# A change to a kernel

A Trainium2 kernel in raw Bass. Each change is traced through the code before it is run; then its result is given, and at the end why.

## The inputs

From the reference program:

~~~python
kernel_name = 'mk_decoder_preln_d1_seqx_r8_d85b9a'
~~~

The reference program's inputs, by name, type and shape:

~~~text
x: float32 [16, 56, 128]
ctx_1024: float32 [16, 1500, 128]
fside_BxS2_0: float32 [16, 1500]
L0_attn_qkv_w: float32 [384, 128]
L0_attn_qkv_b: float32 [384]
L0_attn_proj_w: float32 [128, 128]
L0_attn_proj_b: float32 [128]
L0_xattn_Wq: float32 [128, 128]
L0_xattn_Wk: float32 [128, 128]
L0_xattn_Wv: float32 [128, 128]
L0_xattn_Wo: float32 [128, 128]
L0_ffn_Wg: float32 [128, 32]
L0_ffn_W1: float32 [32, 128, 64]
L0_ffn_W2: float32 [32, 64, 128]
L0_ffn_W3: float32 [32, 128, 64]
L0_ffn_Ws1: float32 [128, 128]
L0_ffn_Ws2: float32 [128, 128]
L0_ffn_Ws3: float32 [128, 128]
~~~

## The kernel

This version passes the check below. Parts that the changes do not touch are left out, as marked.

~~~python
from contextlib import ExitStack
import numpy as np
import concourse.bass as bass
from concourse import mybir
from concourse.alu_op_type import AluOpType as ALU
F32 = mybir.dt.float32
F16 = mybir.dt.float16
U32 = mybir.dt.uint32
ACT = mybir.ActivationFunctionType
AX = mybir.AxisListType
B, S, D, H = 16, 56, 128, 16
HD = D // H
NKEY, KT = 1500, 12
KP = NKEY // KT
T = B * S
TT = T // 128
G = 4
HG = H // G
BIG = 32768.0
TWO_BIGS = float(np.array([BIG, BIG], np.float16).view(np.float32)[0])
SQ = float(HD) ** 0.5
SCALE = 1.0 / SQ
VW = H * (HD + 1)
NE, TOPK, HE = 32, 4, 64
CAP = 4 * T * TOPK // NE
NP = NE // 2
NW = 4
CH = NKEY // 3
ROUNDS = 6
ND = KT // 2
MAXROW = 127
HI_ROW, LO_ROW = 3, 7
EPS = 1e-5
HALF = T // 2
NFIRST, NREST = 4, 4 * (G - 1)
PARTS = [((0, 4), (4, B)), ((0, 4), (4, B // 2), (B // 2, B))]
SELF_ROWS = 97
EARLY = 1
OUT_STEP = 13
PREP = ["K0", "K1", "K2", "V0", "V1", "V2"]
MISC = ["V0", "V1", "sel", "K0", "tr", "K1", "mt", "K2", "V2"]
SMALL = {2: "sel", 3: "tr", 4: "mt"}
LARGE = ["V0", "V1", "K0", "K1", "K2", "V2"]
TAIL = {(B - 2, "V0"): "out", (B - 2, "K1"): "norm", (B - 1, "V0"): "logits"}
OFFSET = {"K": 3, "V": 2, "s": -1, "t": -1, "m": 1}
BEFORE_LOOP = 2 * B + 1
def live(r, c):
    return not isinstance(r, int) or 0 <= 3 * r + c < B
def prep_live(r, c):
    return not isinstance(r, int) or EARLY <= 3 * r + c < B
def used(r, c, use):
    return (prep_live if use[0] in "KV" else live)(r, c + OFFSET[use[0]]) or tail(r, c, use) is not None
def tail(r, c, use):
    return TAIL.get((3 * r + c, use)) if isinstance(r, int) else None
def uses_before(r, c):
    i = 3 * r + c if isinstance(r, int) else c
    n = BEFORE_LOOP + sum(used(0, j, u) for j in range(-2, i) for u in MISC)
    return n if isinstance(r, int) else n + 3 * len(MISC) * r
def misc_index(r, c, use):
    i = 3 * r + c if isinstance(r, int) else c
    return uses_before(r, c) + [u for u in MISC if used(0, i, u)].index(use)
def batch_index(r, c, use):
    return misc_index(r, c - OFFSET[use[0]], use)
def early(r, c):
    return isinstance(r, int) and 3 * r + c < EARLY
def round_of(d):
    return (1, d + 3) if d < 3 else (2, d - 3)
def self_uses(j):
    return [u for u, lag in (("tr", 3), ("sel", 2)) if 0 <= j - lag < B] + ["out"] * (j == OUT_STEP)
def self_index(r, c, use):
    j = 2 * r + c if isinstance(r, int) else c
    n = sum(len(self_uses(k)) for k in range(j)) + self_uses(j).index(use)
    return n if isinstance(r, int) else n + 2 * 2 * r
def self_live(r, c):
    return not isinstance(r, int) or 0 <= 2 * r + c < B
def build(nc, x_d, ctx_d, bias_d, qkv_w, qkv_b, proj_w, proj_b, wq, wk, wv, wo,
          wg, w1, w2, w3, ws1, ws2, ws3, out_d):
    with ExitStack() as stack:
        sb = lambda n, s, d: stack.enter_context(nc.sbuf_tensor(n, s, d))
        sem = lambda n: stack.enter_context(nc.semaphore(n))
# ... lines 81 to 89 left out
        before = sb("before", [128, 128], F16)
# ... lines 91 to 118 left out
        xt32, yt = late[:, 0], late[:, 1]
        qsb = [sb(f"qsb{n}", [128, H, S], F16) for n in range(3)]
        ks = [sb(f"ks{n}", [128, G, NKEY], F16) for n in range(3)]
        kself = ks[2][:, :, 0:T]
# ... lines 123 to 135 left out
        fold = sb("fold", [120, S], F32)
        mrow = sb("mrow", [H, S], F16)
        mself = sb("mself", [112, B, 8], F32)
        mrow_self = sb("mrow_self", [128, 112], F16)
# ... lines 140 to 165 left out
        ps = stack.enter_context(nc.psum_tensor("ps", [128, 8, 512], F32))
# ... lines 167 to 215 left out
        misc_done = sem("misc_done")
        misc_read = sem("misc_read")
        norm_step = sem("norm_step")
        tok_ok = sem("tok_ok")
# ... lines 220 to 230 left out
        ks_ok = [sem(f"ks_ok{n}") for n in range(3)]
        mrow_in = [sem(f"mrow_in{n}") for n in range(3)]
        mx_psum = sem("mx_psum")
        mx_read = sem("mx_read")
# ... lines 235 to 260 left out
        TILES = ((0, 4), (4, TT))
        X = ((0, 512), (512, T))
        OUT_TILES = ((0, HALF // 128), (HALF // 128, TT))
        SELF_W, CROSS_W = 0, 4
        def by_group(w):
            return w.rearrange("p (g j e) -> p g j e", g=G, j=HG)
        def by_column(w):
            return w.rearrange("p (j e g) -> p g j e", j=HG, g=G)
        def split_matmul(out, a1, a2, b1, b2):
            nc.tensor.matmul(out, a1, b1, start=True, stop=False)
            nc.tensor.matmul(out, a1, b2, start=False, stop=False)
            return nc.tensor.matmul(out, a2, b1, start=False, stop=True)
        def use_filled(r, c, use):
            if early(r, c):
                return prep_psum, len(PREP) * (3 * r + c) + PREP.index(use) + 1
            return misc_done, batch_index(r, c, use) + 1
        def use_read(r, c, use):
            if early(r, c):
                return prep_read[use[0]], 3 * (3 * r + c) + int(use[1]) + 1
            return misc_read, batch_index(r, c, use) + 1
        def use_bank(r, c, use):
            return ps[:, (6, 4, 5)[int(use[1])], :] if early(r, c) else misc
        def turned(part, r, c):
            return ct_ok[part][c % 3], 16 * (r + c // 3 + 1)
        def scores_before(r, c):
            return B + 2 * KT * (3 * r + c)
        def keys_in(r, c):
            return ks_ok[c % 3], 5 * 16 * (r + c // 3 + 1)
        def queries_in(r, c):
            return qsb_ok[c % 3], 3 * 16 * (r + c // 3 + 1)
        block = stack.enter_context(nc.Block())
        @block.sync
        def _(sp):
# ... lines 294 to 307 left out
            def load_ctx(b):
                if b >= B:
                    return
                if b >= 2:
                    sp.wait_ge(ch_ok[1], b - 1)
                else:
                    sp.wait_ge(ctx_clear, 1)
                sp.dma_start(ctx[b % 2][0:KP], ctx_d[b].rearrange("(p t) d -> p t d", t=KT)
                             ).then_inc(ctx_loaded[b % 2], 16)
# ... lines 317 to 329 left out
            def query_stacks(k):
                a, z = PARTS[0][k]
                sp.wait_ge(qd_ok[k], 5)
                for g in range(G):
                    for row0, part in ((0, 0), (32, 0), (64, 1)):
                        sp.dma_start(qs[row0:row0 + 32, a:z, HG * g:HG * g + HG, :],
                                     qd[part][32 * g:32 * g + 32, a:z]).then_inc(qs_ok[k], 16)
            def bias_rows(b):
                for row, row0 in ((HI_ROW, 0), (LO_ROW, 32)):
                    sp.dma_start(ks[b % 3][row::32], brow[row0 + b:row0 + b + 1].rearrange("o (n k) -> o n k", n=1)
                                 .to_broadcast([1, HG * G, NKEY])).then_inc(ks_ok[b % 3], 16)
            def load_queries(b):
                k = 0 if b < 4 else 1 if b < B // 2 else 2
                sp.wait_ge(qd_ok[k], 10 if k < 2 else 5)
                for row, part in ((0, 0), (1, 0), (2, 1)):
                    sp.dma_start(qsb[b % 3][row::4], qd[part][:, b]).then_inc(qsb_ok[b % 3], 16)
            def key_stacks(b):
                if b < EARLY:
                    sp.wait_ge(*use_read(0, b, "K2"))
                else:
                    sp.wait_ge(k_ok, 3 * b)
                for row, part in ((0, 0), (1, 1), (2, 0)):
                    sp.dma_start(ks[b % 3][row::4], k12[:, part]).then_inc(ks_ok[b % 3], 16)
            load_ctx(0)
            load_ctx(1)
            query_stacks(0)
            query_stacks(1)
            transpose_ctx(0)
            load_ctx(2)
            sp.wait_ge(brow_ok, 1)
            sp.wait_ge(big_ok, 1)
            bias_rows(0)
            bias_rows(1)
            key_stacks(0)
            transpose_ctx(1)
            load_ctx(3)
            transpose_ctx(2)
            load_ctx(4)
            load_queries(0)
            key_stacks(1)
            load_queries(1)
            transpose_ctx(3)
            load_ctx(5)
            for i in range(B):
                if i + 2 < B:
                    sp.wait_ge(st_done, scores_before(0, i))
                    key_stacks(i + 2)
                    load_queries(i + 2)
                    bias_rows(i + 2)
                transpose_ctx(i + 4)
                load_ctx(i + 6)
                if i == B - 2:
                    break
            def load_experts(n, a, b_, c_):
                for k, w in enumerate((a, b_, c_)):
                    dst = wf[n][:, k, :]
                    sp.dma_start(dst.rearrange("p (e h) -> p e h", e=2) if k < 2 and len(w.shape) == 3 else dst, w
                                 ).then_inc(we_loaded[n], 16)
            sp.wait_ge(st_done, scores_before(0, B - 2))
            load_experts(0, ws1, ws3, ws2)
            w1v = w1.rearrange("(n e) d h -> n d e h", e=2)
            w3v = w3.rearrange("(n e) d h -> n d e h", e=2)
            w2v = w2.rearrange("(n e) h d -> n (e h) d", e=2)
            def load_pair(u, n):
                if not isinstance(u, int) or u >= NW:
                    sp.wait_ge(wh_ok, u - NW + 1)
                load_experts(n, w1v[u - 1], w3v[u - 1], w2v[u - 1])
            for u in range(1, NW):
                load_pair(u, u)
            with sp.Fori(1, NP // NW, 1) as r:
                for n in range(NW):
                    load_pair(NW * r + n, n)
            load_pair(NP, 0)
            outv = out_d.rearrange("b s d -> (b s) d").rearrange("(j p) d -> p j d", p=128)
            sp.wait_ge(res_ok, 1)
            sp.dma_start(outv[:, 0:OUT_TILES[0][1]], xs[:, 0:OUT_TILES[0][1]]).then_inc(out_ok, 16)
            sp.wait_ge(res_ok, 2)
            sp.dma_start(outv[:, OUT_TILES[1][0]:TT], xs[:, OUT_TILES[1][0]:TT]).then_inc(out_ok, 16)
            sp.wait_ge(out_ok, 32)
        @block.gpsimd
        def _(pool):
            steps = [0]
            def step(ins):
                steps[0] += 1
                ins.then_inc(const_step, 1)
                pool.wait_ge(const_step, steps[0])
            memset, select = nc.gpsimd.memset, nc.gpsimd.affine_select
            memset(mhalf[:], -0.5)
            memset(zero[:], 0.0)
            memset(grp[:], 1.0)
            step(memset(ident[:], 0.0))
            step(select(out=ident[:], in_=ident[:], compare_op=ALU.not_equal, fill=1.0, base=0,
                        pattern=[[-1, 128]], channel_multiplier=1))
            nc.gpsimd.tensor_copy(identh[:], ident[:]).then_inc(ident_ok, 1)
            step(select(out=grp[:], in_=grp[:], compare_op=ALU.is_ge, fill=0.0, base=0,
                        pattern=[[-32, G], [-HD, HG]], channel_multiplier=1))
            select(out=grp[:], in_=grp[:], compare_op=ALU.is_ge, fill=0.0, base=HD - 1,
                   pattern=[[32, G], [HD, HG]], channel_multiplier=-1).then_inc(grp_ok, 1)
            pool.wait_ge(grp_ok, 1)
            for n in range(2):
                last = memset(ctx[n][96:128], 0.0)
            last.then_inc(ctx_clear, 1)
            pool.wait_ge(ctx_clear, 1)
            def rstd_of(n, half):
                pool.wait_ge(ln_step, 3 * (2 * n + half) + 3)
                tiles = slice(*TILES[half])
                nc.gpsimd.tensor_tensor(rstd[:, tiles], veps[:, tiles], mhalf[:, tiles], ALU.pow
                                        ).then_inc(rstd_ok, 1)
            def split_first(b):
                if b >= B:
                    return
                pool.wait_ge(ctx_loaded[b % 2], 16 * (b // 2 + 1))
                if b:
                    pool.wait_ge(*turned(0, 0, b - 1))
                    pool.wait_ge(ch_ok[1], b)
                nc.gpsimd.tensor_tensor(ch[:, 0], ctx[b % 2][:], zero[:].to_broadcast([128, KT, D]), ALU.add
                                        ).then_inc(ch_ok[0], 1)
            def split_second(b):
                if b >= B:
                    return
                pool.wait_ge(ch_ok[0], b + 1)
                if b:
                    pool.wait_ge(*turned(1, 0, b - 1))
                nc.gpsimd.tensor_tensor(ch[:, 1], ctx[b % 2][:], ch[:, 0], ALU.subtract).then_inc(ch_ok[1], 1)
            def split_keys(b, j):
                if b >= B:
                    return
                cols = slice(CH * j, CH * j + CH)
                pool.wait_ge(*use_read(0, b, f"K{j}"))
                if j == 0:
                    pool.wait_ge(*keys_in(0, b - 1))
                nc.gpsimd.tensor_tensor(k12[:, 0, cols], k32[:, cols],
                                        zero[:].rearrange("p a b -> p (a b)").to_broadcast([128, CH]), ALU.add
                                        ).then_inc(k_step, 1)
                pool.wait_ge(k_step, 3 * (b - 1) + j + 1)
                nc.gpsimd.tensor_tensor(k12[:, 1, cols], k32[:, cols], k12[:, 0, cols], ALU.subtract).then_inc(k_ok, 1)
            rstd_of(0, 0)
            rstd_of(0, 1)
            pool.wait_ge(rstd_ok, 2)
            memset(ks[2][0:96, :, T:NKEY], BIG)
            step(memset(ks[2][96:128].rearrange("p g k -> p (g k)").bitcast(F32), TWO_BIGS))
            split_first(0)
            split_second(0)
            pool.wait_ge(ch_ok[1], 1)
            for n in range(2):
                memset(ks[n][:].rearrange("p g k -> p (g k)").bitcast(F32), TWO_BIGS)
            for n in range(3):
                step(memset(qsb[n][:], 0.0))
                for row, fill in ((HI_ROW, BIG), (LO_ROW, 1.0)):
                    last = select(out=qsb[n][:].rearrange("p (g h) q -> p g h q", g=G),
                                  in_=qsb[n][:].rearrange("p (g h) q -> p g h q", g=G), compare_op=ALU.not_equal,
                                  fill=fill, base=-row, pattern=[[0, G], [-32, HG], [0, S]], channel_multiplier=1)
                    if row == HI_ROW:
                        step(last)
            last.then_inc(big_ok, 1)
            pool.wait_ge(big_ok, 1)
            for n in range(3):
                last = memset(v[n][:], 1.0)
            last.then_inc(ones_ok, 1)
            split_first(1)
            split_second(1)
            step(memset(pick[:], 0.0))
            memset(ones_h[:], 1.0)
            memset(before[:], 1.0)
            memset(pairsel[:], 0.0)
            nc.gpsimd.iota(expert_no[:], pattern=[[1, NE]], base=0, channel_multiplier=0,
                           allow_small_or_imprecise_dtypes=True)
            step(select(out=pick[:], in_=pick[:], compare_op=ALU.not_equal, fill=1.0, base=0,
                        pattern=[[-9, 3], [-32, 4], [-1, 9]], channel_multiplier=1))
            select(out=before[:], in_=before[:], compare_op=ALU.is_gt, fill=0.0, base=0,
                   pattern=[[1, 128]], channel_multiplier=-1)
            for row0 in (0, 32):
                last = select(out=pairsel[:], in_=pairsel[:], compare_op=ALU.not_equal, fill=1.0, base=-row0,
                              pattern=[[-2, NP], [-1, 2], [0, HE]], channel_multiplier=1)
                if row0 == 0:
                    step(last)
            last.then_inc(const_ok, 1)
            split_first(2)
            split_second(2)
            rstd_of(1, 0)
            rstd_of(1, 1)
            for j in range(3):
                split_keys(1, j)
            split_first(3)
            split_second(3)
            for i in range(-1, B - 3):
                for j in range(3):
                    split_keys(i + 3, j)
                split_first(i + 5)
                split_second(i + 5)
            def split_experts(u, n, it):
                pool.wait_ge(we_loaded[n], 48 * (it + 1))
                if not isinstance(u, int) or u >= NW:
                    pool.wait_ge(y_done, 2 * (u - NW) + 2)
                nc.gpsimd.tensor_tensor(wh[n][:, 0], wf[n][:], zero[:].to_broadcast([128, 3, 128]), ALU.add
                                        ).then_inc(wh_step, 1)
                pool.wait_ge(wh_step, u + 1)
                nc.gpsimd.tensor_tensor(wh[n][:, 1], wf[n][:], wh[n][:, 0], ALU.subtract
                                        ).then_inc(wh_ok, 1)
            rstd_of(2, 0)
            pool.wait_ge(st_done, scores_before(0, B - 1))
            for u in range(NW):
                split_experts(u, u, 0)
            rstd_of(2, 1)
            with pool.Fori(1, NP // NW, 1) as r:
                for n in range(NW):
                    split_experts(NW * r + n, n, r)
            split_experts(NP, 0, NP // NW)
        @block.tensor
        def _(pe):
            mm, tr = nc.tensor.matmul, nc.tensor.transpose
            pe.wait_ge(ident_ok, 1)
            pe.wait_ge(w_loaded, 6 * 16)
            for half in range(2):
                for n in range(4):
                    last = tr(ps[:, half, 128 * n:128 * n + 128], wnat[:, 4 * half + n], ident[:])
                last.then_inc(wt_psum, 1)
            def transpose_norm(n, half, bank, done):
                a, z = X[half]
                pe.wait_ge(xn_ok, TT * n + z // 128)
                for j in range(a // 128, z // 128):
                    last = tr(ps[:, bank, 128 * j - a:128 * j - a + 128], xn[:, j], ident[:])
                last.then_inc(done, 1)
            def project(weight, half, bank, done):
                cols = slice(HALF * half, HALF * half + HALF)
                split_matmul(ps[:, bank, 0:HALF], wt1[:, weight], wt2[:, weight],
                             xt1[:, cols], xt2[:, cols]).then_inc(done, 1)
            def out_project(n, half, out, done):
                a, z = X[half]
                for j in range(a // 128, z // 128):
                    last = mm(out[:, 128 * j - a:128 * j - a + 128], attn[:, 128 * j:128 * j + 128],
                              wt32[:, n], start=True, stop=True)
                last.then_inc(done, 1)
            def key_project(r, c, j):
                if not early(r, c):
                    pe.wait_ge(misc_read, batch_index(r, c, f"K{j}"))
                if j == 0:
                    pe.wait_ge(*turned(0, r, c))
                    pe.wait_ge(*turned(1, r, c))
                c1, c2 = ct[c % 3][:, 0, 4 * j:4 * j + 4, 0:KP], ct[c % 3][:, 1, 4 * j:4 * j + 4, 0:KP]
                out = use_bank(r, c, f"K{j}")[:, 0:CH].rearrange("p (t k) -> p t k", t=4)
                split_matmul(out, wt1[:, CROSS_W + 1], wt2[:, CROSS_W + 1], c1, c2
                             ).then_inc(use_filled(r, c, "K0")[0], 1)
            def value_project(r, c, j):
                if early(r, c):
                    pe.wait_ge(*use_read(r, c, f"K{j}"))
                else:
                    pe.wait_ge(misc_read, batch_index(r, c, f"V{j}"))
                for t in range(4):
                    last = split_matmul(use_bank(r, c, f"V{j}")[0:KP, 128 * t:128 * t + 128],
                                        ct[c % 3][:, 0, 4 * j + t, 0:KP], ct[c % 3][:, 1, 4 * j + t, 0:KP],
                                        wt1[:, CROSS_W + 2], wt2[:, CROSS_W + 2])
                last.then_inc(use_filled(r, c, "V0")[0], 1)
            prepare = {"K": key_project, "V": value_project}
            for half in range(2):
                transpose_norm(0, half, 2 + half, xt_psum)
            pe.wait_ge(wt2_ok, 2)
            pe.wait_ge(xt2_ok, 2)
            for half in range(2):
                project(SELF_W, half, 4 + half, q_psum)
            pe.wait_ge(b_loaded, 5 * 16)
            for g in range(G):
                for k in range(3):
                    last = mm(ps[32 * k:32 * k + 32, 0, g:g + 1], ident[:, 32 * g:32 * g + 32], bq[:, 1:2],
                              start=True, stop=True)
            last.then_inc(bk_psum, 1)
            for u in range(2 * G):
                g, cols = u // 2, slice(HALF * (u % 2), HALF * (u % 2) + HALF)
                if u == 3:
                    pe.wait_ge(bk_ok, 1)
                if u >= 4:
                    pe.wait_ge(ks2_ok, u - 3)
                k1w, k2w = (wk3[:, n, g].rearrange("p a c -> p (a c)") for n in range(2))
                split_matmul(ps[0:96, (1, 6, 7, 0)[u % 4], 0:HALF], k1w, k2w, xt1[:, cols], xt2[:, cols]
                             ).then_inc(k_psum, 1)
            def self_maxima(r):
                for k in range(4):
                    b = 4 * r + k
                    if not (isinstance(r, int) and r == 0):
                        pe.wait_ge(mself_ok, b - 3)
                    for pair in range(8):
                        last = mm(ps[0:112, k, S * pair:S * pair + S],
                                  qs[0:96, bass.ds(b, 1), 2 * pair:2 * pair + 2, :].rearrange("p o h q -> p (o h q)"),
                                  kself[0:96, pair // 2, bass.ds(S * b, S)], start=True, stop=True)
                    last.then_inc(mself_psum, 1)
            pe.wait_ge(q2_ok, 2)
            pe.wait_ge(ks2_ok, 8)
            pe.wait_ge(qs_ok[0], 12 * 16)
            self_maxima(0)
            pe.wait_ge(qs_ok[1], 12 * 16)
            with pe.Fori(1, B // 4, 1) as r:
                self_maxima(r)
            pe.wait_ge(mself_ok, B)
            tr(ps[:, 0, 0:112], mself[:].rearrange("p b k -> p (b k)"), ident[0:112, 0:112]).then_inc(mselft_psum, 1)
            for use in PREP:
                prepare[use[0]](0, 0, int(use[1]))
            pe.wait_ge(mselfr_ok, 1)
            pe.wait_ge(mself_row, 16)
            pe.wait_ge(prep_read["V"], 3)
            def times_v(vt, pt, keys, first, last_):
                for quad in range(4):
                    mm(obank[32 * quad:32 * quad + 27, 0:168], vt[0:keys, 27 * quad:27 * quad + 27],
                       pt[0:keys, 168 * quad:168 * quad + 168], start=first, stop=last_, skip_group_check=True)
                for quad in range(4):
                    done = mm(obank[32 * quad:32 * quad + 9, 168:224], vt[0:keys, 108 + 9 * quad:117 + 9 * quad],
                              pt[0:keys, 672 + S * quad:672 + S * quad + S], start=False, stop=last_,
                              skip_group_check=True)
                done.then_inc(pv_done, 1)
            def pick_heads():
                for k in range(4):
                    last = mm(misc[0:S, 36 * k:36 * k + 36], osb[:, S * k:S * k + S],
                              pick[:, k % 3].rearrange("p a b -> p (a b)"), start=True, stop=True)
                last.then_inc(misc_done, 1)
            def self_step(r, c):
                j, k = 2 * r + c, c % 2
                if self_live(r, c):
# ... lines 646 to 660 left out
                if self_live(r, c - 3):
                    pe.wait_ge(misc_read, self_index(r, c, "tr"))
                    tr(misc[:, 0:128], tok[:], ident[:]).then_inc(misc_done, 1)
                if self_live(r, c - 1):
# ... lines 665 to 669 left out
                if self_live(r, c - 2):
                    pe.wait_ge(misc_read, self_index(r, c, "sel"))
                    pe.wait_ge(o_read, j - 1)
                    pick_heads()
                if isinstance(r, int) and j == OUT_STEP:
                    pe.wait_ge(misc_read, self_index(r, c, "out"))
                    out_project(0, 0, misc, misc_done)
                if isinstance(r, int) and j == OUT_STEP + 3:
# ... lines 678 to 691 left out
            def router_logits(half, bank):
                a, z = TILES[half]
                pe.wait_ge(xt1_ok, 5 + half)
                for j in range(a, z):
                    last = mm(bank[:, NE * (j - a):NE * (j - a) + NE], xt32[:, 128 * j:128 * j + 128], wg_sb[:],
                              start=True, stop=True)
                return last
            pe.wait_ge(misc_read, BEFORE_LOOP)
            out_project(0, 1, ps[:, 0], o_psum)
            def max_round(r, c, off, k):
# ... lines 702 to 706 left out
                for j in range(HG):
                    if j % 2 == 0 and not (isinstance(r, int) and b == 0 and k == 0):
                        pe.wait_ge(mx_read, 2 * (ROUNDS * b + k) - 1 + j // 2)
                    for upper in range(2):
                        g = k % 2 + 2 * upper
                        first, width = S * (HG * g + j), S if upper else 64
                        last = mm(mxb[64 * upper:64 * upper + width, j, 0:CH],
                                  qsb[n][32 * j:32 * j + 31].rearrange("p h q -> p (h q)")[:, first:first + width],
                                  ks[n][32 * j:32 * j + 31, g, cols], start=True, stop=True)
                    if j % 2:
                        last.then_inc(mx_psum, 1)
            def pv_tile(r, c, t):
                pe.wait_ge(exp_done, scores_before(r, c) + 2 * t + 2)
                if t == 0:
                    pe.wait_ge(misc_read, uses_before(r, c))
                    pe.wait_ge(o_read, B + 3 * r + c)
                times_v(v[c % 3][:, t], p[t % 4], KP, t == 0, t == KT - 1)
            def scores(r, c, s):
                if s == 0:
                    pe.wait_ge(mrow_in[c % 3], 16 * (r + c // 3 + 1))
                for half in range(2):
                    pe.wait_ge(exp_done, scores_before(r, c) + 2 * s + half - 1)
                    for g in (2 * half, 2 * half + 1):
                        last = mm(stb[half][0:KP, 224 * (g % 2):224 * (g % 2) + 224],
                                  ks[c % 3][:, g, KP * s:KP * s + KP],
                                  qsb[c % 3][:, HG * g:HG * g + HG].rearrange("p h q -> p (h q)"),
                                  start=True, stop=True)
                    last.then_inc(st_done, 1)
            def large_use(r, c, use):
                if not used(r, c, use):
                    return
                if tail(r, c, use):
                    pe.wait_ge(misc_read, misc_index(r, c, use))
                else:
                    prepare[use[0]](r, c + OFFSET[use[0]], int(use[1]))
# ... lines 742 to 747 left out
            def small_use(r, c, use):
                if not used(r, c, use):
                    return
                pe.wait_ge(misc_read, misc_index(r, c, use))
                if use == "sel":
                    pe.wait_ge(o_read, B + 3 * r + c)
                    pick_heads()
                elif use == "tr":
                    pe.wait_ge(tok_ok, 3 * r + c + 1)
                    tr(misc[:, 0:128], tok[:], ident[:]).then_inc(misc_done, 1)
                elif use == "mt":
                    pe.wait_ge(mcol_ok, 3 * r + c + 2)
                    mm(misc[0:H, 0:S], mcol[:], fold[:], start=True, stop=True).then_inc(misc_done, 1)
# ... lines 761 to 790 left out
            for c in (1, 2, 3, 4):
                iteration(4, c)
            pe.wait_ge(misc_read, misc_index(4, 4, "tr") + 1)
            pe.wait_ge(mx_read, 2 * ROUNDS * B)
            out_project(1, 1, ps[:, 3], o_psum)
            hb = [[ps[:, 3 * n + k, 0:HALF] for k in range(3)] for n in range(2)]
            yb = [ps[:, 6, 0:HALF], ps[:, 7, 0:HALF]]
            def hidden(u, n, half, part):
                cols = slice(HALF * half, HALF * half + HALF)
                if part == 0 and not (isinstance(u, int) and u == 0):
                    pe.wait_ge(u_ok, 2 * u + half - 1)
                if part == 0 and half == 0:
                    pe.wait_ge(wh_ok, u + 1)
                return split_matmul(hb[half][part], wh[n][:, 0, part], wh[n][:, 1, part], xt1[:, cols], xt2[:, cols])
            def gates(half, pr):
                return mm(hb[half][2], pairsel[:, bass.ds(pr, 1)].rearrange("p o e h -> p (o e h)"),
                          gt[:, HALF * half:HALF * half + HALF], start=True, stop=True)
            def add_ranks(half):
                for j in range(TT):
                    for k in range(TILES[half][0], min(j + 1, TILES[half][1])):
                        last = mm(ps[:, 2, NE * j:NE * j + NE], before[:] if k == j else ones_h[:], chosen_h[:, k],
                                  start=j == 0, stop=half == 1 or k == j, skip_group_check=True)
                return last
            def down(u, n, half, first=False, final=False):
                pe.wait_ge(u2_ok, 2 * u + half + 1)
                for w, uh, k in ((0, u1_sb, 0), (0, u2_sb, 1), (1, u1_sb, 2)):
                    last = mm(yb[half], wh[n][:, w, 2], uh[half], start=first and k == 0, stop=final and k == 2,
                              skip_group_check=True)
                last.then_inc(y_done, 1)
# ... lines 820 to 843 left out
            def unit(u, n):
                for half in range(2):
                    hidden(u, n, half, 0).then_inc(h1_psum, 1)
                    gates(half, u - 1)
                    hidden(u, n, half, 1).then_inc(h_psum, 1)
                    down(u - 1, (n - 1) % NW, half)
# ... lines 850 to 863 left out
        def _(act):
            A = nc.scalar.activation
# ... lines 866 to 876 left out
                A(wt1[:, 4 * half + plain.start:4 * half + 4], src[:, plain], ACT.Copy).then_inc(wt1_ok, 1)
            def norm_out(n, half, bank, done, count):
                a, z = X[half]
                act.wait_ge(done, count)
                if n == 2:
                    A(xt32[:, a:z], ps[:, bank, 0:z - a], ACT.Copy)
                A(xt1[:, a:z], ps[:, bank, 0:z - a], ACT.Copy).then_inc(xt1_ok, 1)
            def second_queries(n, k):
                a, z = PARTS[n][k]
                act.wait_ge(q2_ok, 2 * n + (2 if n == 0 or k == 2 else 1))
                if n:
                    for m in range(2):
                        act.wait_ge(qs_ok[m], 12 * 16)
                mask = blockmask if n else headmask
                for h in range(HG):
                    A(qd[1][:, a:z, h, :], q2[:].rearrange("p (b q) -> p b q", b=B)[:, a:z], ACT.Copy,
                      scale=mask[:, h:h + 1]).then_inc(qd_ok[k], 1)
            for half in range(2):
                norm_out(0, half, 2 + half, xt_psum, half + 1)
            act.wait_ge(b_loaded, 5 * 16)
            for half in range(2):
                act.wait_ge(q_psum, half + 1)
                A(q1[:, HALF * half:HALF * half + HALF], ps[:, 4 + half, 0:HALF], ACT.Identity,
                  bias=bq[:, 0:1]).then_inc(q1_ok, 1)
            act.wait_ge(mask_ok, 1)
            second_queries(0, 0)
            act.wait_ge(bk_psum, 1)
            A(bk[:], ps[0:96, 0, 0:G], ACT.Copy).then_inc(bk_ok, 1)
            act.wait_ge(bk_ok, 1)
            for u in range(2 * G):
                g, cols = u // 2, slice(HALF * (u % 2), HALF * (u % 2) + HALF)
                act.wait_ge(k_psum, u + 1)
                A(kself[0:96, g, cols], ps[0:96, (1, 6, 7, 0)[u % 4], 0:HALF], ACT.Identity,
                  bias=bk[:, g:g + 1]).then_inc(ks1_ok, 1)
            second_queries(0, 1)
            def take_keys(r, c, j):
                act.wait_ge(*use_filled(r, c, f"K{j}"))
                cols = slice(CH * j, CH * j + CH)
                if early(r, c):
                    A(k12[:, 0, cols], use_bank(r, c, f"K{j}")[:, 0:CH], ACT.Copy).then_inc(k1_ok, 1)
                    return
                if not isinstance(r, int) or 3 * r + c > EARLY:
                    act.wait_ge(k_ok, 3 * (3 * r + c - EARLY - 1) + j + 1)
                A(k32[:, cols], misc[:, 0:CH], ACT.Copy).then_inc(misc_read, 1)
            def take_values(r, c, j):
                act.wait_ge(*use_filled(r, c, f"V{j}"))
                A(v[c % 3][0:KP, 4 * j:4 * j + 4, :].rearrange("p t (h e) -> p t h e", h=H)[:, :, :, 0:HD],
                  use_bank(r, c, f"V{j}")[0:KP, :].rearrange("p (t h e) -> p t h e", t=4, h=H), ACT.Copy
                  ).then_inc(use_read(r, c, "V0")[0], 1)
            take = {"K": take_keys, "V": take_values}
            act.wait_ge(mselft_psum, 1)
            A(mrow_self[:], ps[:, 0, 0:112], ACT.Copy, scale=1.0 / BIG).then_inc(mselfr_ok, 1)
            act.wait_ge(mselfr_ok, 1)
            act.dma_start(qs[96:97].rearrange("o b (k h) q -> o (b k) (h q)", k=8), mrow_self[:]
                          ).then_inc(mself_row, 16)
            act.wait_ge(ones_ok, 1)
            act.wait_ge(brow_ok, 1)
            for use in PREP:
                take[use[0]](0, 0, int(use[1]))
            def self_step(r, c):
                j, k = 2 * r + c, c % 2
                if self_live(r, c):
                    act.wait_ge(st_done, j + 1)
                    if not (isinstance(r, int) and j < 2):
                        act.wait_ge(pv_done, j - 1)
                    A(p[k][0:S].rearrange("p (a c) -> p a c", a=2), sbank[k][0:S, :, 0:448], ACT.Exp,
                      scale=SCALE).then_inc(exp_done, 1)
                if self_live(r, c - 3):
                    act.wait_ge(misc_done, self_index(r, c, "tr") + 1)
                    A(attn[:, bass.ds(S * (j - 3), S)], misc[:, 0:S], ACT.Copy).then_inc(misc_read, 1)
                if self_live(r, c - 1):
                    act.wait_ge(pv_done, j)
                    if self_live(r, c - 2):
                        act.wait_ge(misc_done, self_index(r, c, "sel") + 1)
                    A(osb[:], obank[:, 0:224], ACT.Copy).then_inc(o_read, 1)
                if isinstance(r, int) and j == OUT_STEP + 3:
                    norm_out(1, 0, 4, xt_psum, 3)
                if isinstance(r, int) and j == OUT_STEP + 4:
                    act.wait_ge(q_psum, 3)
                    A(q1[:, 0:HALF], ps[:, 5, 0:HALF], ACT.Copy).then_inc(q1_ok, 1)
                if isinstance(r, int) and j == OUT_STEP + 5:
                    second_queries(1, 0)
                    second_queries(1, 1)
            act.wait_ge(clear_ok, 1)
            for c in (0, 1, 2):
                self_step(0, c)
            with act.Fori(0, 5, 1) as r:
                for c in (3, 4):
                    self_step(r, c)
            for c in range(3, 9):
                self_step(5, c)
            for use in ("K0", "K1", "K2"):
                take[use[0]](0, 1, int(use[1]))
            norm_out(1, 1, 1, xt_psum, 4)
            act.wait_ge(pv_done, B)
            def exponential(r, c, s, half):
                tile = B + KT * (3 * r + c) + s
                act.wait_ge(st_done, scores_before(r, c) + 2 * s + half + 1)
                if half == 0:
                    act.wait_ge(pv_done, tile - 3)
                A(p[s % 4][0:KP, 448 * half:448 * half + 448], stb[half][0:KP, 0:448], ACT.Exp, scale=SCALE
                  ).then_inc(exp_done, 1)
            def iteration(r, c):
                i = 3 * r + c
                for d in range(ND):
                    use = SMALL.get(d)
                    if use and used(r, c, use):
                        act.wait_ge(misc_done, misc_index(r, c, use) + 1)
                        if use == "sel":
                            act.wait_ge(tok_ok, 3 * r + c)
                            A(heads[:], misc[0:S, 0:144], ACT.Copy).then_inc(misc_read, 1)
                        if use == "tr":
                            A(attn[:, bass.ds(S * (i - 1), S)], misc[:, 0:S], ACT.Copy).then_inc(misc_read, 1)
                        if use == "mt":
                            A(mrow[:], misc[0:H, 0:S], ACT.Copy, scale=1.0 / BIG).then_inc(misc_read, 1)
                            act.wait_ge(misc_read, misc_index(r, c, use) + 1)
                            act.dma_start(qsb[(c + 1) % 3][MAXROW:MAXROW + 1], mrow[:]
                                          ).then_inc(mrow_in[(c + 1) % 3], 16)
                    if live(r, c):
                        exponential(r, c, 2 * d, 0)
                        exponential(r, c, 2 * d, 1)
                    use = LARGE[d]
                    if used(r, c, use):
                        if tail(r, c, use) == "norm":
                            norm_out(2, 0, 6, misc_done, misc_index(r, c, use) + 1)
                        elif not tail(r, c, use):
                            take[use[0]](r, c + OFFSET[use[0]], int(use[1]))
                    if live(r, c):
                        exponential(r, c, 2 * d + 1, 0)
                        exponential(r, c, 2 * d + 1, 1)
                    if d == 0 and live(r, c - 1):
                        act.wait_ge(pv_done, B + KT * i)
                        A(osb[:], obank[:, 0:224], ACT.Copy).then_inc(o_read, 1)
                    if d == 1 and isinstance(r, int) and i == B - 1:
                        act.wait_ge(misc_read, misc_index(r, c, "V0") + 1)
                        A(prob[:, 0:4], logit[:, 0:4], ACT.Exp).then_inc(rt_exp, 1)
            act.wait_ge(q_psum, 4)
            A(q1[:, HALF:T], ps[:, 0, 0:HALF], ACT.Copy).then_inc(q1_ok, 1)
            iteration(0, -1)
            second_queries(1, 2)
            iteration(0, 0)
            with act.Fori(0, 4, 1) as r:
                for c in (1, 2, 3):
                    iteration(r, c)
            for c in (1, 2, 3, 4):
                iteration(4, c)
            norm_out(2, 1, 4, xt_psum, 5)
            act.wait_ge(rt_step, 12)
            A(prob[:, 4:TT], logit[:, 4:TT], ACT.Exp).then_inc(rt_exp, 1)
            def silu(u, half):
                step = 2 * u + half
                act.wait_ge(h1_psum, step + 1)
                if not (isinstance(u, int) and u == 0):
                    act.wait_ge(u_ok, step - 1)
                A(act_sb[half], ps[:, 3 * half, 0:HALF], ACT.Silu).then_inc(silu_ok, 1)
            def first_part(u, half):
                step = 2 * u + half
                act.wait_ge(u_ok, step + 1)
                if not (isinstance(u, int) and step < 2):
                    act.wait_ge(y_done, step - 1)
                A(u1_sb[half], u_sb[half], ACT.Copy).then_inc(u1_ok, 1)
            silu(0, 0)
            silu(0, 1)
            first_part(0, 0)
            first_part(0, 1)
            silu(1, 0)
            silu(1, 1)
            first_part(1, 0)
            with act.Fori(2, NP + 1, 1) as u:
                silu(u, 0)
                first_part(u - 1, 1)
                silu(u, 1)
                first_part(u, 0)
            first_part(NP, 1)
            for half in range(2):
                act.wait_ge(y_done, 2 * NP + 1 + half)
                A(yt[:, HALF * half:HALF * half + HALF], ps[:, 6 + half, 0:HALF], ACT.Copy).then_inc(yt_ok, 1)
        @block.vector
        def _(dve):
            V = nc.vector
            def norm_stats(n, half):
                tiles, before = range(*TILES[half]), 3 * (2 * n + half)
                for j in tiles:
                    last = V.bn_stats(stats[:, j], xs[:, j])
                last.then_inc(ln_step, 1)
                dve.wait_ge(ln_step, before + 1)
                for j in tiles:
                    last = V.bn_aggr(mv[:, j], stats[:, j])
                last.then_inc(ln_step, 1)
                dve.wait_ge(ln_step, before + 2)
                V.tensor_scalar_add(veps[:, tiles.start:tiles.stop], mv[:, tiles.start:tiles.stop, 1], EPS
                                    ).then_inc(ln_step, 1)
            def norm_apply(n, half):
                dve.wait_ge(rstd_ok, 2 * n + half + 1)
                for j in range(*TILES[half]):
                    V.tensor_scalar(xn[:, j], xs[:, j], mv[:, j, 0:1], rstd[:, j:j + 1],
                                    ALU.subtract, ALU.mult).then_inc(xn_ok, 1)
            def norm_out(n, half, bank, done):
                a, z = X[half]
                dve.wait_ge(xt1_ok, 2 * n + half + 1)
                V.tensor_tensor(xt2[:, a:z], ps[:, bank, 0:z - a], xt1[:, a:z], ALU.subtract).then_inc(done, 1)
            def first_queries(n, k):
                a, z = PARTS[n][k]
                dve.wait_ge(q1_ok, 2 * n + (2 if n == 0 or k == 2 else 1))
                if n:
                    for m in range(2):
                        dve.wait_ge(qs_ok[m], 12 * 16)
                shape = [128, z - a, HG, S]
                mask = blockmask if n else headmask
                V.tensor_tensor(qd[0][:, a:z],
                                q1[:].rearrange("p (b o q) -> p b o q", b=B, o=1)[:, a:z].to_broadcast(shape),
                                mask[:].rearrange("p (a h b) -> p a h b", a=1, b=1).to_broadcast(shape),
                                ALU.mult).then_inc(qd_ok[k], 1)
            def add_to_x(tiles, bank, done):
                a, z = tiles
                V.tensor_tensor(xs[:, a:z], xs[:, a:z],
                                bank[:, 0:128 * (z - a)].rearrange("p (j d) -> p j d", d=D), ALU.add
                                ).then_inc(done, 1)
            dve.wait_ge(x_loaded, 16)
            for half in range(2):
                norm_stats(0, half)
            for half in range(2):
                norm_apply(0, half)
            dve.wait_ge(grp_ok, 1)
            V.tensor_reduce(blockmask[:], grp[:], axis=AX.X, op=ALU.add)
            V.tensor_reduce(headmask[:], grp[:].rearrange("p g h -> p h g"), axis=AX.X, op=ALU.add).then_inc(mask_ok, 1)
            for half in range(2):
                dve.wait_ge(wt1_ok, half + 1)
                if half == 0:
                    V.tensor_tensor(wk3[:, 1], ps[:, 0, 128:256].rearrange("p (g a c) -> p g a c", g=G, a=1)
                                    .to_broadcast([128, G, 3, 32]), wk3[:, 0], ALU.subtract)
                src, plain = ps[:, half, :].rearrange("p (n e) -> p n e", n=4), slice(2 * half, 4)
                if half:
# ... lines 1110 to 1138 left out
            def take_keys(j):
                dve.wait_ge(k1_ok, j + 1)
                V.tensor_tensor(k12[:, 1, CH * j:CH * j + CH], use_bank(0, 0, f"K{j}")[:, 0:CH],
                                k12[:, 0, CH * j:CH * j + CH], ALU.subtract).then_inc(prep_read["K"], 1)
            def self_maxima(r):
                for k in range(4):
                    b = 4 * r + k
                    dve.wait_ge(mself_psum, b + 1)
                    V.tensor_reduce(mself[:, bass.ds(b, 1), :].rearrange("p o k -> p (o k)"),
                                    ps[0:112, k, 0:8 * S].rearrange("p (k s) -> p k s", k=8),
                                    axis=AX.X, op=ALU.max, negate=True).then_inc(mself_ok, 1)
# ... lines 1150 to 1161 left out
            def normalize(batches, src, done):
                part = src[0:S, 0:144].rearrange("p (k a e) -> p k a e", k=4, a=4)
                V.reciprocal(rec[:], part[:, :, :, HD]).then_inc(norm_step, 1)
                dve.wait_ge(norm_step, batches + 1)
                V.tensor_tensor(tok[0:S, 0:96].rearrange("p (a k e) -> p k a e", a=4, k=3), part[:, 0:3, :, 0:HD],
                                rec[:, 0:3, :].rearrange("p k (a o) -> p k a o", o=1).to_broadcast([S, 3, 4, HD]),
                                ALU.mult)
                V.tensor_tensor(tok[0:S, 96:128].rearrange("p (a e) -> p a e", a=4), part[:, 3, :, 0:HD],
                                rec[:, 3, :].rearrange("p (a o) -> p a o", o=1).to_broadcast([S, 4, HD]),
                                ALU.mult).then_inc(done, 1)
            def self_step(r, c):
# ... lines 1173 to 1180 left out
                if self_live(r, c - 2):
                    dve.wait_ge(misc_done, self_index(r, c, "sel") + 1)
                    normalize(j - 2, misc, misc_read)
                if isinstance(r, int) and j == OUT_STEP:
                    dve.wait_ge(xb_ok, 1)
                    dve.wait_ge(misc_done, self_index(r, c, "out") + 1)
                    add_to_x(TILES[0], misc, misc_read)
                    dve.wait_ge(misc_read, self_index(r, c, "out") + 1)
                    norm_stats(1, 0)
                if isinstance(r, int) and j == OUT_STEP + 1:
# ... lines 1191 to 1213 left out
            def step(ins):
                steps[0] += 1
                ins.then_inc(rt_step, 1)
                dve.wait_ge(rt_step, steps[0])
            def shifted_logits(half, bank, done, count):
                j = slice(*TILES[half])
                n = j.stop - j.start
                lg = bank[:, 0:n * NE].rearrange("p (j e) -> p j e", e=NE)
                step(V.tensor_reduce(rmax[:, j], lg, axis=AX.X, op=ALU.max))
                V.tensor_tensor(logit[:, j], lg, rmax[:, j].rearrange("p (j o) -> p j o", o=1).to_broadcast([128, n, NE]),
                                ALU.subtract).then_inc(done, 1)
                dve.wait_ge(done, count)
# ... lines 1226 to 1265 left out
            def iteration(r, c):
                i = 3 * r + c
                for d in range(ND):
                    if SMALL.get(d) == "sel" and used(r, c, "sel"):
                        dve.wait_ge(misc_read, misc_index(r, c, "sel") + 1)
                        normalize(B + i - 1, heads, tok_ok)
                    off, k = round_of(d)
# ... lines 1273 to 1275 left out
                    if tail(r, c, use) == "out":
                        dve.wait_ge(misc_done, misc_index(r, c, use) + 1)
                        add_to_x(TILES[0], misc, misc_read)
                        dve.wait_ge(misc_read, misc_index(r, c, use) + 1)
                        norm_stats(2, 0)
                    elif tail(r, c, use) == "norm":
                        norm_out(2, 0, 6, misc_read)
                    elif tail(r, c, use) == "logits":
                        dve.wait_ge(st_done, scores_before(r, c))
                        dve.wait_ge(misc_done, misc_index(r, c, use) + 1)
                        shifted_logits(0, misc, misc_read, misc_index(r, c, use) + 1)
                    if isinstance(r, int) and i == -1 and d == 0:
                        dve.wait_ge(q1_ok, 4)
# ... lines 1289 to 1310 left out
            def shared(half):
                dve.wait_ge(silu_ok, half + 1)
                dve.wait_ge(h_psum, half + 1)
                V.tensor_tensor(u_sb[half], ps[:, 3 * half + 1, 0:HALF], act_sb[half], ALU.mult).then_inc(u_ok, 1)
            def second_part(u, half):
                dve.wait_ge(u1_ok, 2 * u + half + 1)
                V.tensor_tensor(u2_sb[half], u_sb[half], u1_sb[half], ALU.subtract).then_inc(u2_ok, 1)
# ... lines 1318 to 1336 left out
            def gated(u, half):
                step = 2 * u + half
                dve.wait_ge(silu_ok, step + 1)
                dve.wait_ge(h_psum, step + 1)
                V.tensor_tensor(mid_sb[half], ps[:, 3 * half + 1, 0:HALF], act_sb[half], ALU.mult).then_inc(mid_ok, 1)
                if not (isinstance(u, int) and step == 2):
                    second_part(*((u, 0) if half else (u - 1, 1)))
                dve.wait_ge(mid_ok, step - 1)
                dve.wait_ge(u1_ok, step - 1)
                V.tensor_tensor(u_sb[half], ps[:, 3 * half + 2, 0:HALF], mid_sb[half], ALU.mult).then_inc(u_ok, 1)
# ... lines 1347 to 1355 left out
_INS = ["x", "ctx_1024", "fside_BxS2_0", "L0_attn_qkv_w", "L0_attn_qkv_b", "L0_attn_proj_w", "L0_attn_proj_b",
        "L0_xattn_Wq", "L0_xattn_Wk", "L0_xattn_Wv", "L0_xattn_Wo", "L0_ffn_Wg", "L0_ffn_W1", "L0_ffn_W2",
        "L0_ffn_W3", "L0_ffn_Ws1", "L0_ffn_Ws2", "L0_ffn_Ws3"]
def kernel(**inputs):
# ... lines 1360 to 1365 left out
    for name in _INS:
        a = _np.ascontiguousarray(inputs[name])
        arrays[f"in_{name}"] = a
        args.append(nc.dram_tensor(f"in_{name}", a.shape, _mybir.dt.from_np(a.dtype), kind="ExternalInput").ap())
    out = nc.dram_tensor("out", (B, S, D), _mybir.dt.float32, kind="ExternalOutput").ap()
# ... lines 1371 to 1375 left out
~~~

## The check

Each version is built for the chip and then run in the instruction-level simulator with its race detector on. The run must end, and the outputs must be finite and agree with the reference within bounds. A version can fail by a data race, a semaphore race, a deadlock, NaN or inf, wrong values, a read of memory that it has not written, or a refusal by the build. The simulator fills memory that was never written with NaN and refuses most reads of bytes that still belong to an earlier tile. The race detector takes semaphore waits and drains, with what follows from them, as order. Queue order serves between TensorE's matmuls and transposes, except in the row-tile case below; on another engine it does not order a compute instruction's write after an earlier compute instruction's read, whatever the distance. It also counts as data races, when nothing orders them, two engines on one PSUM bank and 32-partition quadrant, reads included; two matmuls from different row tiles of one tiling mode into one bank and quadrant; and two Pool instructions in which different Q7 cores both read or both write the same 16 partitions, the cores being counted from each operand's start partition. A wait on an engine's compute instruction covers its earlier compute instructions. Most reads of SBUF or PSUM bytes last written under another tensor's name are refused, padding included.

## Change 1, to the kernel above

~~~diff
--- before.py
+++ after.py
@@ -463,6 +463,9 @@
                                         ).then_inc(k_step, 1)
                 pool.wait_ge(k_step, 3 * (b - 1) + j + 1)
                 nc.gpsimd.tensor_tensor(k12[:, 1, cols], k32[:, cols], k12[:, 0, cols], ALU.subtract).then_inc(k_ok, 1)
+            def send_maxima(i):
+                pool.wait_ge(misc_read, misc_index(0, i, "mt") + 1)
+                pool.dma_start(qsb[(i + 1) % 3][MAXROW:MAXROW + 1], mrow[:]).then_inc(mrow_in[(i + 1) % 3], 16)
             rstd_of(0, 0)
             rstd_of(0, 1)
             pool.wait_ge(rstd_ok, 2)
@@ -513,10 +516,14 @@
             split_first(3)
             split_second(3)
             for i in range(-1, B - 3):
-                for j in range(3):
+                for j in range(2):
                     split_keys(i + 3, j)
+                send_maxima(i)
+                split_keys(i + 3, 2)
                 split_first(i + 5)
                 split_second(i + 5)
+            for i in range(B - 3, B - 1):
+                send_maxima(i)
             def split_experts(u, n, it):
                 pool.wait_ge(we_loaded[n], 48 * (it + 1))
                 if not isinstance(u, int) or u >= NW:
@@ -989,9 +996,6 @@
                             A(attn[:, bass.ds(S * (i - 1), S)], misc[:, 0:S], ACT.Copy).then_inc(misc_read, 1)
                         if use == "mt":
                             A(mrow[:], misc[0:H, 0:S], ACT.Copy, scale=1.0 / BIG).then_inc(misc_read, 1)
-                            act.wait_ge(misc_read, misc_index(r, c, use) + 1)
-                            act.dma_start(qsb[(c + 1) % 3][MAXROW:MAXROW + 1], mrow[:]
-                                          ).then_inc(mrow_in[(c + 1) % 3], 16)
                     if live(r, c):
                         exponential(r, c, 2 * d, 0)
                         exponential(r, c, 2 * d, 1)
~~~

### Trace

1. The diff, in order.
 - Hunk 1 adds the Pool helper `send_maxima(i)`: it waits on `misc_read`, then a Pool DMA copies `mrow` to row 127 of `qsb[(i + 1) % 3]` and adds 16 to `mrow_in[(i + 1) % 3]`.
 - Hunk 2 calls it in Pool's loop between `split_keys(i + 3, 1)` and `split_keys(i + 3, 2)` for i = -1..12, and after the loop for i = 13, 14, ahead of `rstd_of(2, 0)`.
 - Hunk 3 removes from ACT's "mt" branch the self-wait on `misc_read` and the ACT DMA.

2. Operands. `mrow` is [16, 56] F16 and the destination is [1, 16, 56] F16: 896 elements each, no cast. The Trainium skill's page "DMA: Bandwidth & Descriptors" lets Pool issue plain DMAs, with 16 on the semaphore only once data has landed. Legal.

3. Indices. `used(0, i, "mt")` is `live(0, i + 1)`, true for i = -1..14, so all 16 sends have a fill. For i = -1 the destination is `qsb[0]`, matching PE's `mrow_in[c % 3]` with count 16. For i = 2 it is `qsb[0]` again, count 32, and `scores` at c = 3, r = 0 asks 16*(0+1+1) = 32. They agree.

4. Can ACT overwrite `mrow` while Pool's DMA still reads it? The next write is at d = 4 of iteration i+1, after exponentials waiting on `st_done` from `scores(i+1)`. PE issued those after `pe.wait_ge(mrow_in[c % 3], ...)`, the DMA's completion. Ordered.

5. Can row 127 be overwritten under a reader? `scores(i-2)` reads that `qsb` buffer. ACT's "mt" increment at i follows exponentials of iteration i, hence PE's earlier scores, and Pool waits on that increment. `load_queries` writes rows 0, 1, 2 mod 4; 127 is 3 mod 4. Pool's own memset was waited through `big_ok`. No conflict.

6. Does the Pool loop stall? At i = -1, `split_keys(2, 0)` needs `keys_in(0, 1)`, loaded by SP before its loop from `split_keys(1, ...)`. At i = 5, K0 needs `keys_in(0, 7)`, which SP issues after `st_done` shows scores 4 complete. Those needed send 3, already passed. The misc order K0, tr, K1, mt, K2 fits the new call position. `transpose_ctx` is left out, so its waits are not checked; no printed wait there closes a cycle.

7. The two trailing sends, counted. `BEFORE_LOOP` is 33. Uses: iteration -2 has 3, -1 has 7, 0 has 7, 1..12 have 108. So `uses_before` at 13 is 158, with V0, V1, sel, tr, mt, V2; mt is 162 and send 13 waits for 163. Iteration 14 begins at 164: V0 (tail "out") 164, sel 165, tr 166, K1 (tail "norm") 167, mt 168. Send 14 waits for `misc_read` 169.

8. What must happen for K1's use 167? `TAIL` has `(B - 2, "K1"): "norm"`. ACT runs `norm_out(2, 0, 6, misc_done, ...)` and DVE runs `norm_out(2, 0, 6, misc_read)`, which increments `misc_read` to 168. The tail body of `large_use` is left out, but this bank must hold the transposed third norm: `transpose_norm` waits `xn_ok` at 7*2 + 4 = 18. Those increments come from `norm_apply(2, 0)`, which waits `rstd_ok` >= 5.

9. Who gives the fifth `rstd_ok`? The four earlier calls are `rstd_of(0, 0)`, `(0, 1)`, `(1, 0)`, `(1, 1)`. The fifth is `rstd_of(2, 0)`, now behind `send_maxima(14)` in Pool's program.

10. Can send 14 be released first? PE's "mt" at 14 begins with `pe.wait_ge(misc_read, misc_index(r, c, use))` = 168, which requires K1's read. Also, LARGE puts K1 at d = 3 and SMALL puts mt at d = 4. So Pool waits for mt, mt waits for K1's norm, DVE's norm waits for `rstd_of(2, 0)`, and that waits behind Pool's send. The circle is closed and does not depend on timing. Previously Pool left its loop after i = 12 and reached `rstd_of(2, 0)` with no wait on iteration 14's mt.

11. Weighing. Data order around `mrow` and row 127 holds, and earlier iterations progress. The circular wait in iteration 14 occurs on every schedule; its one unseen link is the tail body, fixed by its printed consumers. The forecast is a hang near the end of the cross-attention loop.

Verdict before the run: it deadlocks (chance of passing: 4 in 100).

### Result

The version deadlocked.

~~~text
DeadlockException: Deadlock detected!
simulate(): machine quiescent with 28 timeline(s) still parked — deadlock:
  core 0 I-4053: parked on SemWait { wait: SyncWait { sync_type: semaphore, id: 152, ant_name: Some("tok_ok"), wait_mode: sem_ge_imm, wait_value: Some(15), wait_reg: None }, receive_overhead_ns: 29 }
  core 0 I-5745: parked on SemWait { wait: SyncWait { sync_type: semaphore, id: 149, ant_name: Some("misc_done"), wait_mode: sem_ge_imm, wait_value: Some(167), wait_reg: None }, receive_overhead_ns: 8 }
  core 0 I-6615: parked on SemWait { wait: SyncWait { sync_type: semaphore, id: 114, ant_name: Some("rstd_ok"), wait_mode: sem_ge_imm, wait_value: Some(5), wait_reg: None }, receive_overhead_ns: 7 }
[cut]
~~~

## Trying a fix

Steps 9 and 10 found it. DVE parks on `rstd_ok` 5; `tok_ok` 15 fits PE's "tr" at iteration 14, `misc_done` 167 ACT's; the list is cut. `rstd_of(2, 0)` must precede send 14, yet follow send 13, which `scores(14)` needs.

~~~diff
--- before.py
+++ after.py
@@ -523,6 +523,7 @@
                 split_first(i + 5)
                 split_second(i + 5)
-            for i in range(B - 3, B - 1):
-                send_maxima(i)
+            send_maxima(B - 3)
+            rstd_of(2, 0)
+            send_maxima(B - 2)
             def split_experts(u, n, it):
                 pool.wait_ge(we_loaded[n], 48 * (it + 1))
@@ -534,5 +535,4 @@
                 nc.gpsimd.tensor_tensor(wh[n][:, 1], wf[n][:], wh[n][:, 0], ALU.subtract
                                         ).then_inc(wh_ok, 1)
-            rstd_of(2, 0)
             pool.wait_ge(st_done, scores_before(0, B - 1))
             for u in range(NW):
~~~

`rstd_of(2, 0)` waits for `ln_step` 15, given by `norm_stats(2, 0)` after the "out" tail of iteration 14, which needs send 13 but not send 14. The fifth `rstd_ok` then frees DVE, K1's norm and "mt", so send 14 follows. Counts stay unchanged. The risk is a race report on the new Pool DMA that the hang hid, or a left-out wait; the printed waits order `mrow` and row 127, so a pass is likely. Chance of passing: 89 in 100.

The patched version passed the check.

The pass confirms the new Pool order and, with it, that no race lay behind the hang; the patched version was not run on a chip. The patch cures the fault and gives up no part of the change: both trailing sends stay on Pool. That `rstd_of(2, 0)` must "follow send 13", and that the "out" tail "needs send 13", likely holds, but rests on left-out PE lines and was not tested.

## Why change 1 failed

An engine's stream does not pass an unmet wait, so a wait moved to Pool holds back all that Pool issues after it. Before the change ACT waited for its own "mt" copy and sent it, and Pool went from its loop to `rstd_of(2, 0)` with no wait on iteration 14's "mt".

A chip would hang too (not run there): the Trainium skill's page "Debugging Trainium Hangs" lists an unsatisfiable set of semaphore waits as a usual kernel-level cause.

The trace in hindsight. The forecast was right. Steps 9 and 10 decided it. Step 7's counts hold: 33, 158, 163, 164, 168, 169. Step 8's 18 and 5 hold.

Step 11 is false in "its one unseen link is the tail body": the call of `norm_apply(2, 0)` is not printed either. The trace closed the cycle through K1's norm, use 167. The message shows it closing earlier, at "tr": DVE is likely parked before its `normalize` of iteration 14, so ACT does not reach "mt". The Pool end is the same.

The failing run got as far as iteration 14, which settles step 6's doubt about stalls in the earlier iterations. The patched version's pass bears out steps 4 and 5 on `mrow` and row 127.

To carry over. When a transfer and its wait move to another engine's stream, list what that engine issues after the new wait, and check whether the awaited event depends on any of it, especially in the last iterations, where special-case uses replace the regular ones.
